# A change to a kernel

A Trainium2 kernel in raw Bass. Each change is traced through the code before it is run; then its result is given, and at the end why.

## The inputs

From the reference program:

~~~python
kernel_name = 'mk_gnn_preln_d4_gnn_r32_41ba97'
~~~

The reference program's inputs, by name, type and shape:

~~~text
x: float32 [3125, 128]
src: int32 [103125]
dst: int32 [103125]
edge_attr_64: float32 [103125, 64]
edge_type_100: int32 [103125]
L0_gnn_msg_w1: float32 [192, 128]
L0_gnn_msg_b1: float32 [128]
L0_gnn_msg_w2: float32 [128, 128]
L0_gnn_msg_b2: float32 [128]
L0_gnn_upd_w1: float32 [256, 128]
L0_gnn_upd_b1: float32 [128]
L0_gnn_upd_w2: float32 [128, 128]
L0_gnn_upd_b2: float32 [128]
L1_gnn_W: float32 [128, 128]
L1_gnn_attn: float32 [256]
L1_gnn_rel_emb: float32 [100, 1]
L2_gnn_W: float32 [128, 128]
L2_gnn_b: float32 [128]
L3_gnn_W_self: float32 [128, 128]
L3_gnn_b_self: float32 [128]
L3_gnn_W_neigh: float32 [128, 128]
L3_gnn_b_neigh: float32 [128]
~~~

## The kernel

This version passes the check below. Parts that the changes do not touch are left out, as marked.

~~~python
from contextlib import ExitStack
import concourse.bass as bass
from concourse import mybir
F32 = mybir.dt.float32
F16 = mybir.dt.float16
BF16 = mybir.dt.bfloat16
I32 = mybir.dt.int32
ALU = mybir.AluOpType
ACT = mybir.ActivationFunctionType
AX = mybir.AxisListType
ds = bass.ds
P = 128
D = 128
N = 3125
NT = -(-N // P)
# ... lines 16 to 18 left out
E = 103125
EC = -(-E // P)
ER = E - (P - 1) * EC
NREL = 100
BINS = NT * NT
ROW = D + 4
CH = 13
NCH = EC // CH
assert EC % (2 * CH) == 0
G = 4
RING = 8
BUFS = 4
SUMS = 4
LOOPS = ((E + BINS * P) // P + NT * (G - 1)) // G * G // (G * RING)
TT = LOOPS * RING * G
TCOL = -(-TT // P)
DUMMY = NT * P * NT
QP = 32
# ... lines 37 to 46 stand in the diff
BANK = 512
CUTS = [(a, min(a + BANK, NP)) for a in range(0, NP, BANK)]
INTERNAL = "Internal"
def back(i, k, n):
    return (i + (k - n) // RING if (k - n) // RING else i), (k - n) % RING
def loads(nc, engine, ap, top):
    return nc.values_load_multi_w_load_instructions(
        ap, engines=[engine], min_val=0, max_val=top,
        skip_runtime_bounds_check_because="the table counts bins: its values are in range by construction")[1]
class Chain:
    def __init__(self, eng, sem, count=None):
        self.eng, self.sem, self.value = eng, sem, [0] if count is None else count
    def __call__(self, ins):
        ins.then_inc(self.sem, 1)
        self.value[0] += 1
# ... lines 62 to 68 stand in the diff
    with ExitStack() as top:
        def tsb(name, shape, dt=F32):
            return top.enter_context(nc.sbuf_tensor(name, shape, dt))
        def sem(name):
            return top.enter_context(nc.semaphore(name))
# ... lines 74 to 88 left out
        S = tsb("S", [P, NT + 1, D + 1])
# ... lines 90 to 102 left out
        tmem = msb("tile_tables", [P, 3 * TT])
        tilei = tmem[0:1, :].bitcast(I32).rearrange("p (k t) -> p k t", k=3)
        keep = msb("keep", [P, TT])
# ... lines 106 to 110 left out
        with ExitStack() as srt:
            def sb(name, shape, dt=F32):
                return srt.enter_context(nc.sbuf_tensor(name, shape, dt))
# ... lines 114 to 124 left out
            zrow = sb("zrow", [P, BLK, ROW])
            s_cl = sem("padding_cleared")
            offs = sb("offs", [P, NT])
            incb = sb("incb", [P, BINS])
            kidx = sb("kidx", [P, 3, TCOL])
            cnt = sb("cnt", [NT, 8, NT])
# ... lines 131 to 145 stand in the diff
            s_st = sem("p_tables_stored")
            s_pn = sem("p_projected")
            s_pa = sem("p_parts_by_act")
            s_pp = sem("p_rests_by_dve")
            fullr = nc.dram_tensor("padding_tiles", [NT, WHOLE * (G - 1)], I32, kind=INTERNAL).ap()
            assert G == 4 and BINS % PADP == 0
            first_part, second_part, first_rest, third_part = ({} for _ in range(4))
            for n in range(NQ + 1):
# ... lines 154 to 162 stand in the diff
                NS = -(-EC // SUB)
                PW = P - 16
                def fb(name, shape, dt=F32):
                    return ctx.enter_context(nc.sbuf_tensor(name, shape, dt))
                raw = tmem[:, 0:3 * EC].bitcast(I32).rearrange("p (k c) -> p k c", k=3)
                hi = tmem[:, 3 * EC:5 * EC].bitcast(I32).rearrange("p (k c) -> p k c", k=2)
# ... lines 169 to 174 left out
                wraw = [fb("wraw%d" % k, [P, P]) for k in range(2)]
                wturn = fb("wturn", [P, 2, P])
                b2col = fb("b2col", [P, 1])
                at = fb("at", [P, 2])
                dcol = fb("dcol", [P, 3], I32)
                dcolf = fb("dcolf", [P, 3])
                iotam = fb("iotam", [P, 4, QP])
                iotaj = fb("iotaj", [P, 4, QP])
                sums25 = fb("sums25", [P, NT])
                same = fb("same", [P, P])
# ... lines 185 to 194 stand in the diff
                tp = ctx.enter_context(nc.psum_tensor("ln_tp0", [P, 2, BANK], F32))
                px = ctx.enter_context(nc.psum_tensor("pn_px", [P, 2, BANK], F32))
                wt = ctx.enter_context(nc.psum_tensor("w_tp", [P, 4, P], F32))
                s_ix = sem("p_indices")
                s_xl = sem("p_nodes")
                s_ld = sem("p_weights")
                s_pd = sem("p_padding")
                s_z = sem("p_zero_row")
# ... lines 203 to 213 left out
                def _(sp):
                    sp.wait_ge(s_pd, 4)
                    for k, a in enumerate((src, dst, et)):
                        row = (1, 0, 2)[k]
                        av = a[0:(P - 1) * EC].rearrange("(p c) -> p c", c=EC)
                        sp.dma_start(raw[0:PW, row, :], av[0:PW, :]).then_inc(s_ix, 16)
                        sp.dma_start(raw[PW:P - 1, row, :], av[PW:P - 1, :]).then_inc(s_ix, 16)
                        sp.dma_start(raw[P - 1:P, row, 0:ER], a[(P - 1) * EC:E].rearrange("(p c) -> p c", p=1)).then_inc(s_ix, 16)
# ... lines 222 to 228 left out
                    sp.dma_start(c1col[:], c1.rearrange("(d a) -> d a", a=1)).then_inc(s_ld, 16)
                    sp.dma_start(b2col[:], b2.rearrange("(d a) -> d a", a=1)).then_inc(s_ld, 16)
                    sp.dma_start(c2bc[:], c2.partition_broadcast(P)).then_inc(s_ld, 16)
                    sp.dma_start(b1bc[:], b1.partition_broadcast(P)).then_inc(s_ld, 16)
# ... lines 233 to 243 stand in the diff
                    act.dma_start(X[:, 0:NT - 1, :], x[0:(NT - 1) * P, :].rearrange("(t p) d -> p t d", p=P)).then_inc(s_xl, 16)
                    act.dma_start(X[0:NR, NT - 1, :], x[(NT - 1) * P:N, :]).then_inc(s_xl, 16)
                    act.wait_ge(s_z, 2)
                    for k in range(1, BLK // ZR):
                        nc.scalar.activation(zrow[:, k * ZR:(k + 1) * ZR, :], zrow[:, 0:ZR, :], ACT.Copy)
# ... lines 249 to 273 left out
                    for k, name in enumerate(("WsT", "WnT")):
# ... lines 275 to 281 left out
                    act.dma_start(rowinc.rearrange("(a b) -> a b", a=NT), cnt[:, 6, :]).then_inc(s_st, 16)
                    act.wait_ge(s_dv, 4)
                    act.dma_start(padr.rearrange("k (s d) -> s k d", s=NT), pout[:]).then_inc(s_st, 16)
                    act.dma_start(fullr, fout[:]).then_inc(s_st, 16)
                @block.gpsimd
                def _(pool):
                    def line(out, pattern, base=0, step=0):
                        return nc.gpsimd.iota(out, pattern=pattern, base=base, channel_multiplier=step,
                                              allow_small_or_imprecise_dtypes=True)
                    nc.gpsimd.memset(zrow[:, 0:ZR, :], 0.0).then_inc(s_z, 1)
                    pool.wait_ge(s_z, 1)
                    nc.gpsimd.memset(zrow[:, 0:ZR, D:D + 2], -1.0).then_inc(s_z, 1)
                    line(dcol[:, 0:1], [[0, 1]], step=1)
                    line(iotam[:], [[0, 4], [1, QP]])
                    line(iotaj[:], [[1, 4], [0, QP]])
                    line(iota25[:], [[1, NT]])
                    line(rep32[:], [[1, QP], [0, SUB]])
                    line(rep25[:], [[1, NT], [0, SUB]])
                    nc.gpsimd.memset(ident[:], 0.0).then_inc(s_z, 1)
                    pool.wait_ge(s_z, 3)
                    nc.gpsimd.affine_select(out=ident[:], in_=ident[:], compare_op=ALU.not_equal, fill=1.0, base=0,
                                            pattern=[[-1, P]], channel_multiplier=1)
                    nc.gpsimd.memset(runs[:], 0.0).then_inc(s_con, 1)
                    line(iota32[:], [[1, QP]])
                    line(edges[:], [[NT, NT]], base=NT)
# ... lines 307 to 318 stand in the diff
                                            pattern=[[1, P]], channel_multiplier=-1)
                    nc.gpsimd.tensor_copy(identh[:], ident[:]).then_inc(s_con, 1)
                    nc.gpsimd.memset(PN[:, NT, :, :], 0.0)
                    pool.wait_ge(s_ld, 16 * 19)
                    nc.gpsimd.memset(relt[:, 0:1], 0.0)
                @block.vector
                def _(dve):
                    link = Chain(dve, s_ch)
                    lnk = Chain(dve, s_ln["chain"])
                    def onehots(n):
# ... lines 329 to 332 left out
                        nc.vector.tensor_tensor(ohs[:, n % 2, :, 0:w], rep32[:, :, 0:w],
                                                tile[:, 1, c].unsqueeze(1).to_broadcast([P, QP, w]), ALU.is_equal)
                        nc.vector.tensor_tensor(ohd[:, n % 2, :, 0:w], rep25[:, :, 0:w],
                                                tile[:, 0, c].unsqueeze(1).to_broadcast([P, NT, w]),
                                                ALU.is_equal).then_inc(s_oh, 1)
                    nc.vector.memset(X[:, NT - 1, :], 0.0).then_inc(s_pd, 1)
                    nc.vector.memset(w1bb[:], 0.0).then_inc(s_pd, 1)
                    nc.vector.memset(raw[:, 2, ER:EC], 0).then_inc(s_pd, 1)
                    nc.vector.memset(raw[:, 0:2, ER:EC], NP - 1).then_inc(s_pd, 1)
                    nc.vector.memset(eps[:], EPS)
                    link(nc.vector.memset(ones[:], 1.0))
                    dve.wait_ge(s_xl, 32)
# ... lines 345 to 350 left out
                    dve.wait_ge(s_ix, 16 * 9)
                    link(nc.vector.tensor_single_scalar(hi[:], raw[:, 0:2, :], 7, ALU.logical_shift_right))
# ... lines 353 to 360 left out
                    link(nc.vector.tensor_single_scalar(raw[:, 0:2, :], raw[:, 0:2, :], P - 1, ALU.bitwise_and))
# ... lines 362 to 365 left out
                    nc.vector.scalar_tensor_tensor(binf[:], tile[:, 1, :], float(NT), tile[:, 0, :], ALU.mult, ALU.add)
                    dve.wait_ge(s_con, 2)
                    nc.vector.tensor_single_scalar(dcol[:, 1:2], dcol[:, 0:1], QP - 1, ALU.bitwise_and)
                    link(nc.vector.tensor_single_scalar(dcol[:, 2:3], dcol[:, 0:1], 5, ALU.logical_shift_right))
                    link(nc.vector.tensor_copy(dcolf[:], dcol[:]))
                    nc.vector.tensor_scalar(sums25[:], iota25[:], dcolf[:, 1:2], None, ALU.is_equal)
                    link(nc.vector.tensor_scalar(same[:], iotam[:].rearrange("p a b -> p (a b)"), dcolf[:, 1:2], None, ALU.is_equal))
# ... lines 373 to 375 left out
                    for d in range(NT):
                        v = runs[:].rearrange("p h (q d) -> p d (h q)", d=NT)[:, d, :]
                        last = nc.vector.tensor_tensor_scan(v, ones[:, 0:1].to_broadcast([P, 4 * NCH]), v, 0.0, ALU.mult, ALU.add)
                    last.then_inc(s_dv, 1)
# ... lines 380 to 386 stand in the diff
                    link(nc.vector.tensor_scalar(cnt[:, 7, 2:3], cnt[:, 3, NT - 1:NT], float(G - 1), None, ALU.add))
                    link(nc.vector.tensor_copy(cnti[:, 0, 0:1], cnt[:, 7, 2:3]))
                    link(nc.vector.tensor_single_scalar(cnti[:, 1, 0:1], cnti[:, 0, 0:1], -G, ALU.bitwise_and))
                    nc.vector.tensor_copy(cnt[:, 7, 0:1], cnti[:, 1, 0:1]).then_inc(s_dv, 1)
                    dve.wait_ge(s_tp, 2)
                    link(nc.vector.tensor_copy(cnt[:, 7, 1:2], wt[0:NT, 2, NT:NT + 1]))
                    link(nc.vector.tensor_scalar(cnt[:, 6, :], cnt[:, 3, :], cnt[:, 7, 1:2], None, ALU.add))
                    link(nc.vector.tensor_tensor(cnt[:, 3, :], cnt[:, 6, :], cnt[:, 2, :], ALU.subtract))
# ... lines 395 to 419 stand in the diff
                    dve.wait_ge(s_tp, 3)
                    nc.vector.tensor_copy(offs[:], wt[:, 3, 0:NT])
                @block.tensor
                def _(pe):
# ... lines 424 to 451 left out
                    nc.tensor.matmul(px[0:NT, 0, 2 * P:3 * P], b2col[:].to_broadcast([P, NT]), wl["u1b"][:], start=True,
# ... lines 453 to 456 left out
                    nc.tensor.matmul(wt[0:NT, 2, NT:NT + 1], later[0:NT, 0:NT], cnt[:, 7, 0:1], start=True, stop=True).then_inc(s_tp, 1)
                    pe.wait_ge(s_dv, 3)
                    nc.tensor.matmul(wt[:, 3, 0:NT], before[:], runs[:, NCH - 1, 3 * NT:4 * NT], start=True, stop=False)
                    nc.tensor.matmul(wt[:, 3, 0:NT], same[0:NT, :], cnt[:, 4, :], start=False, stop=True).then_inc(s_tp, 1)
            with ExitStack() as ctx:
# ... lines 462 to 470 left out
                BODIES = NCH // 2
# ... lines 472 to 475 left out
                rows = sb2("rows", [P, 2, CH, ROW])
# ... lines 477 to 483 left out
                posi = sb2("posi", [P, 2, CH], I32)
# ... lines 485 to 496 left out
                junk4 = unused[:, CH * P:CH * P + 4 * BINS].rearrange("p (j b) -> p j b", j=4)
                o = (CH * P + 4 * BINS) // 2 + 2
# ... lines 499 to 525 left out
                tili = sb2("tili", [P, 4, TCOL], I32)
                tilk = sb2("tilk", [P, TCOL])
                junk = sb2("junk", [P, 2 * TCOL])
                s_tc = sem("s_tile_chain")
                s_ts = sem("s_tiles_ready")
# ... lines 531 to 541 left out
                def load(eng, i, b, h):
                    c0 = (i * 2 + h) * CH
                    eav = ea[0:(P - 1) * EC, :].rearrange("(p c) d -> p c d", c=EC)
                    eng.dma_start(ef[0:PW, b, h, :, :], eav[0:PW, ds(c0, CH), :]).then_inc(s_row[b][h], 16)
                    eng.dma_start(ef[PW:P - 1, b, h, :, :], eav[PW:P - 1, ds(c0, CH), :]).then_inc(s_row[b][h], 16)
                def load_last(eng, i, b, h, n):
                    c0 = (P - 1) * EC + (i * 2 + h) * CH
# ... lines 549 to 565 stand in the diff
                        for b in range(2):
                            for h in range(2):
# ... lines 568 to 573 stand in the diff
                            load(sp, i, i % 2, h)
                            n = min(CH, ER - (i * 2 + h) * CH)
                            if n > 0:
# ... lines 577 to 582 stand in the diff
                    def first(g):
                        k = min(4, NT - 4 * g)
                        act.wait_ge(s_pn, g + 1)
                        nc.scalar.activation(PN[:, 4 * g:4 * g + k, 0, :], pe_q[:, g % 2, 0:k * P].rearrange("p (t d) -> p t d", d=D),
# ... lines 587 to 602 left out
                    def indices(i, h, first):
# ... lines 604 to 607 left out
                        nc.scalar.activation(rows[:, h, :, D:D + 2].rearrange("p c k -> p k c"),
                                             lo[:, :, ds((i * 2 + h) * CH, CH)], ACT.Copy)
                        nc.scalar.activation(rows[:, h, :, D + 2:D + 3].squeeze(2), relc[:, h, :], ACT.Copy).then_inc(s_idx, 1)
                    def step(i, first, final):
# ... lines 612 to 625 left out
                    step(0, True, False)
                    with act.Fori(1, BODIES - 1) as i:
                        step(i, False, False)
                    act.wait_ge(s_ts, 1)
                    act.dma_start(tilef.rearrange("(p j) -> p j", j=TCOL), tilk[:]).then_inc(s_to, 16)
                    act.dma_start(tiler.rearrange("k (p j) -> p k j", j=TCOL), tili[:, 0:3, :]).then_inc(s_to, 16)
                    step(BODIES - 1, False, True)
                    act.wait_ge(s_to, 32)
                    act.wait_ge(s_te, BODIES * PAIRS)
                    act.wait_ge(s_pos, 2 * BODIES)
                    act.dma_start(keep[:], tilef[0:TT].partition_broadcast(P)).then_inc(s_tl, 16)
                    for k in range(3):
                        act.dma_start(tilei[:, k, :], tiler[k:k + 1, 0:TT]).then_inc(s_tl, 16)
                    projected(BODIES - 1, PAIRS - 1)
# ... lines 640 to 646 left out
                def _(dve):
                    def begin(i, h, first):
                        n = i * 2 + h
                        c = ds(n * CH, CH)
# ... lines 651 to 657 left out
                        nc.vector.tensor_tensor(ohF[:, h, :, :], iota32[:].unsqueeze(1).to_broadcast([P, CH, QP]),
                                                tile[:, 1, c].unsqueeze(2).to_broadcast([P, CH, QP]), ALU.is_equal)
                        nc.vector.tensor_tensor(ohD[:, h, :, :], iota25[:].unsqueeze(1).to_broadcast([P, CH, NT]),
                                                tile[:, 0, c].unsqueeze(2).to_broadcast([P, CH, NT]), ALU.is_equal)
                        nc.vector.tensor_copy(loc[:, h, :], lo[:, 0, c])
                        for j in range(4):
                            b = slice(QP * j, QP * j + QP)
                            last = nc.vector.tensor_tensor(base[b, h, :, j, :], runs[b, ds(n, 1), :].rearrange("p a (q d) -> p (a q) d", d=NT),
                                                           offs[b, :].unsqueeze(1).to_broadcast([QP, 4, NT]), ALU.add)
                        last.then_inc(s_hv, 1)
                        dve.wait_ge(s_hv, n + 1)
                        for c in range(CH):
                            last = nc.vector.scalar_tensor_tensor(junkW[:, c, :], iotar[:], typc[:, h, c:c + 1], relt[:],
                                                                  ALU.is_equal, ALU.mult, accum_out=relc[:, h, c:c + 1])
                            if c in LOW:
                                a, b = LOW[c]
                                nc.vector.tensor_tensor(ohL[:, h, a:b, :], iotah[:].unsqueeze(1).to_broadcast([P, b - a, P]),
                                                        loc[:, h, a:b].unsqueeze(2).to_broadcast([P, b - a, P]), ALU.is_equal)
# ... lines 676 to 682 left out
                    def places(i, h):
                        n = i * 2 + h
                        for c in range(CH):
                            if c % 4 == 0:
                                dve.wait_ge(s_br, n * 4 + c // 4 + 1)
                            last = nc.vector.scalar_tensor_tensor(junkR[:, c, :], br[:, c // 4 % 2, c % 4, :], binc[:, h, c:c + 1],
                                                                  later[:], ALU.is_equal, ALU.mult, accum_out=rank[:, h, c:c + 1])
# ... lines 690 to 698 left out
                        nc.vector.scalar_tensor_tensor(posf[:, h, :], look[:, h, :], -1.0, rank[:, h, :], ALU.add,
                                                       ALU.subtract).then_inc(s_lc, 1)
                    link_t = Chain(dve, s_tc)
                    def tables(part):
# ... lines 703 to 711 stand in the diff
                                k, j = n // TCOL, n % TCOL
                                ins = nc.vector.tensor_scalar(junk4[:, j % 4, :], incb[:], kidx[:, k, j:j + 1], None, ALU.is_le,
                                                              ALU.add, accum_out=table[:, k, j:j + 1])
                                if j % 4 == 3:
                                    link(ins)
                            return
                        nc.vector.tensor_tensor(tilk[:], table[:, 0, :], table[:, 1, :], ALU.is_equal)
                        link(nc.vector.tensor_tensor(table[:, 2, :], table[:, 2, :], table[:, 1, :], ALU.is_equal))
# ... lines 720 to 723 left out
                        link(nc.vector.scalar_tensor_tensor(table[:, 1, :], table[:, 3, :], -float(NT), table[:, 1, :],
# ... lines 725 to 727 left out
                        nc.vector.scalar_tensor_tensor(junk[:, 0:TCOL], table[:, 3, :], float(P * NT), table[:, 1, :],
                                                       ALU.mult, ALU.add)
                        link(nc.vector.tensor_copy(tili[:, 2, :], kidx[:, 1, :]))
                        link(nc.vector.tensor_single_scalar(tili[:, 3, :], tili[:, 2, :], SUMS * G - 1, ALU.bitwise_and))
                        link(nc.vector.tensor_copy(table[:, 0, :], tili[:, 3, :]))
                        link(nc.vector.tensor_scalar(table[:, 0, :], table[:, 0, :], float(DUMMY), None, ALU.add))
                        link(nc.vector.tensor_tensor(junk[:, TCOL:2 * TCOL], table[:, 0, :], junk[:, 0:TCOL], ALU.subtract))
                        link(nc.vector.tensor_tensor(junk[:, TCOL:2 * TCOL], junk[:, TCOL:2 * TCOL], table[:, 2, :], ALU.mult))
                        nc.vector.tensor_tensor(tili[:, 2, :], junk[:, 0:TCOL], junk[:, TCOL:2 * TCOL], ALU.add).then_inc(s_ts, 1)
# ... lines 737 to 759 left out
                    with dve.Fori(2 + PIECES, BODIES) as i:
# ... lines 761 to 766 left out
                    positions(BODIES - 1, 1, False)
                    def rest(g):
# ... lines 769 to 772 left out
                        nc.vector.tensor_tensor(pr[:, g % 2, 0:k, :], pe_q[:, g % 2, 0:k * P].rearrange("p (t d) -> p t d", d=D),
                                                PN[:, 4 * g:4 * g + k, 0, :], ALU.subtract).then_inc(s_pp, 1)
                    def third(g):
                        k = min(4, NT - 4 * g)
                        dve.wait_ge(s_pa, second_part[g])
                        nc.vector.tensor_tensor(PN[:, 4 * g:4 * g + k, 2, :], pr[:, g % 2, 0:k, :], PN[:, 4 * g:4 * g + k, 1, :],
                                                ALU.subtract).then_inc(s_pp, 1)
                    for g in range(NQ + 1):
# ... lines 781 to 784 left out
                        if g == 0:
                            nc.vector.tensor_tensor(X[:], X[:], c2bc[:].unsqueeze(1).to_broadcast([P, NT, D]), ALU.add)
                @block.tensor
                def _(pe):
# ... lines 789 to 797 left out
                    def bin_rows(i, h, g, first):
# ... lines 799 to 801 left out
                        for c in range(4 * g, min(4 * g + 4, CH)):
                            last = nc.tensor.matmul(br[:, g % 2, c % 4, :], binh[:, h, c:c + 1].to_broadcast([P, P]), identh[:],
                                                    start=True, stop=True)
                        last.then_inc(s_br, 1)
                    def lookups(i, h, part, first):
                        n = i * 2 + h
                        if part == 0:
# ... lines 809 to 815 left out
                        for q in PARTS[part]:
# ... lines 817 to 820 left out
                        if part == 2:
# ... lines 822 to 828 left out
                    def step(i, m, b, first, final):
                        for q in range(PAIRS):
# ... lines 831 to 839 left out
                            if not (final and h):
# ... lines 841 to 845 left out
                                if r == 5:
                                    for part in range(3):
                                        lookups(*to, part, False)
# ... lines 849 to 851 left out
                    for part in range(3):
                        lookups(0, 0, part, True)
                    assert BODIES % 2
                    step(0, 0, 0, True, False)
                    step(1, 0, 1, False, False)
                    with pe.Fori(1, BODIES // 2) as m:
                        for b in range(2):
                            step(m * 2 + b, m, b, False, False)
                    step(BODIES - 1, BODIES // 2, 0, False, True)
                    project(BODIES - 1, PAIRS - 1, False)
                    pe.wait_ge(s_cq, BODIES * PAIRS)
                    for g in range(NQ):
# ... lines 864 to 866 left out
                        nc.tensor.matmul(pe_q[:, g % 2, 0:k * D].rearrange("p (t d) -> p t d", d=D), ones[0:1, :],
                                         b1bc[0:1, :].unsqueeze(1).to_broadcast([1, k, D]), start=True, stop=False, skip_group_check=True)
                        for t in range(4 * g, 4 * g + k):
                            o = (t % 4) * P
                            last = nc.tensor.matmul(pe_q[:, g % 2, o:o + D], HT[:, t * P:(t + 1) * P], wl["w1a"][:], start=False,
                                                    stop=True, skip_group_check=True)
                        last.then_inc(s_pn, 1)
# ... lines 874 to 910 stand in the diff
                            if c in (0, 4, 8):
                                pool.wait_ge(s_cq, i * PAIRS + NEED[h][c // 4])
                                pool.sem_inc(s_go, 1)
                            pool.indirect_dma_start(
                                sortd, bass.IndirectOffsetOnAxis(ap=posi[:, h, c:c + 1], axis=0),
                                rows[:, h, c, :], None).then_inc(s_sc[h], 16)
                    for i in range(BODIES):
                        step(i)
                    pool.wait_ge(s_cl, 16 * PIECES_OF_PADDING)
                    for h in range(2):
                        pool.wait_ge(s_sc[h], 16 * CH * BODIES)
        with ExitStack() as ctx:
            def sb(name, shape, dt=F32):
                return ctx.enter_context(nc.sbuf_tensor(name, shape, dt))
# ... lines 925 to 929 left out
            rt = sb("rt", [P, RING, G, ROW])
# ... lines 931 to 965 left out
            sv = sortd.rearrange("(m j p) w -> m p j w", p=P, j=2 * G)
            GROUPS = LOOPS * RING
            def load(eng, m, r):
                eng.dma_start(rt[:, 2 * r:2 * r + 2, :, :].rearrange("p k j w -> p (k j) w"),
                              sv[ds(m, 1)].squeeze(0)).then_inc(s_rt[r], 16)
            def load_freed(eng, i, k, final):
                if k % 2 == 0 and not (final and k):
# ... lines 973 to 977 left out
                    if k:
                        load(eng, (i + 1) * (RING // 2) + k // 2 - 1, k // 2 - 1)
                    else:
                        load(eng, i * (RING // 2) + RING // 2 - 1, RING // 2 - 1)
            @block.sync
            def _(sp):
                def step(i, k):
                    n = i * RING + k
                    rows = loads(nc, mybir.EngineType.SP, tilei[0:1, 2, ds(n * G, G)], DUMMY + SUMS * G - 1)
                    for j in range(G):
                        sp.wait_ge(s_acc, n * G + j + 1)
                        sp.dma_start(ar[:, ds(rows[j], P, NT), :].rearrange("a p c -> p a c"),
                                     acc[:, k % SUMS, j, :].rearrange("p (a c) -> p a c", a=2)).then_inc(s_w[k % SUMS], 16)
                for r in range(RING // 2):
                    load(sp, r, r)
                with sp.Fori(0, LOOPS) as i:
                    for k in range(RING):
                        step(i, k)
# ... lines 996 to 998 left out
            def _(pool):
                def onehots(i, k, first):
# ... lines 1001 to 1005 left out
                    for j in range(G - 1):
                        last = nc.gpsimd.tensor_scalar(ohs[:, k % BUFS, j, :], iota128[:], rt[:, k, j, D + 1:D + 2], None, ALU.is_equal)
# ... lines 1008 to 1023 left out
                with pool.Fori(1, LOOPS - 1) as i:
# ... lines 1025 to 1033 left out
            def _(act):
# ... lines 1035 to 1045 left out
                def step(i, k, first, final):
# ... lines 1047 to 1064 left out
                for k in range(RING):
                    step(0, k, True, False)
                with act.Fori(1, LOOPS - 1) as i:
                    for k in range(RING):
                        step(i, k, False, False)
                for k in range(RING):
                    step(LOOPS - 1, k, False, True)
                negative(LOOPS - 1, RING - 1, False)
            @block.tensor
            def _(pe):
# ... lines 1075 to 1083 left out
                def tiles(hid_of, pair_of, first):
                    if hid_of:
                        ih, kh = hid_of
                        nh = ih * RING + kh
                        dt = loads(nc, mybir.EngineType.PE, tilei[0:1, 0, ds(nh * G, G)], NT)
# ... lines 1089 to 1097 left out
                    for j in range(G):
# ... lines 1099 to 1107 left out
                        if hid_of:
                            for part in range(3):
                                last = nc.tensor.matmul(px[:, kh % 2, j, :], dT[:, kh % 2, j, :],
                                                        PN[:, ds(dt[j], 1), part, :].squeeze(1), start=(part == 0), stop=(part == 2))
# ... lines 1112 to 1122 left out
                def step(i, k, first):
# ... lines 1124 to 1129 left out
                for k in range(RING):
                    step(0, k, True)
                with pe.Fori(1, LOOPS) as i:
                    for k in range(RING):
                        step(i, k, False)
# ... lines 1135 to 1139 left out
            def _(dve):
                nc.vector.tensor_copy(iota16[:], iota128[:].unsqueeze(2).to_broadcast([P, P, G]))
# ... lines 1142 to 1146 left out
                def onehots(i, k, first):
# ... lines 1148 to 1151 left out
                    nc.vector.tensor_tensor(ohd4[:, k % BUFS, :, :], iota16[:], low16[:, k, :].unsqueeze(1).to_broadcast([P, P, G]),
                                            ALU.is_equal).then_inc(s_od, 1)
# ... lines 1154 to 1159 left out
                def collect(i, k, first, j):
# ... lines 1161 to 1169 left out
                    nc.vector.scalar_tensor_tensor(acc[:, k % SUMS, j, :], before,
                                                   keep[:, at:at + 1] if isinstance(at, int) else keep[:, ds(at, 1)],
                                                   pm[:, j // 2, j % 2, :], ALU.mult, ALU.add).then_inc(s_acc, 1)
                def place(i, k):
                    return loads(nc, mybir.EngineType.DVE, tilei[0:1, 1, ds((i * RING + k) * G, 1)], NT)[0]
                def sums(i, k, first, st):
# ... lines 1176 to 1179 left out
                    Sv = S[:, ds(st, 1), :].squeeze(1)
                    nc.vector.tensor_tensor(Sv, Sv, ps[:, k % 2, 0:D + 1], ALU.add).then_inc(s_sa, 1)
                def source_onehot(i, k, first):
# ... lines 1183 to 1186 left out
                    nc.vector.tensor_scalar(ohs[:, k % BUFS, G - 1, :], iota128[:], rt[:, k, G - 1, D + 1:D + 2], None,
                                            ALU.is_equal).then_inc(s_o3, 1)
                def step(i, k, first, final):
# ... lines 1190 to 1213 left out
                for k in range(RING):
                    step(0, k, True, False)
                with dve.Fori(1, LOOPS - 1) as i:
                    for k in range(RING):
                        step(i, k, False, False)
                for k in range(RING):
                    step(LOOPS - 1, k, False, True)
# ... lines 1221 to 1229 left out
        assert HALF[0][1] * P % BANK == 0
        with ExitStack() as lay:
# ... lines 1232 to 1237 left out
            assert NT % R == 0
# ... lines 1239 to 1241 left out
            with ExitStack() as ctx:
                def sb(name, shape, dt=F32):
                    return ctx.enter_context(nc.sbuf_tensor(name, shape, dt))
# ... lines 1245 to 1260 left out
                s_tc = sem("u_sums_copied")
# ... lines 1262 to 1287 left out
                def _(pool):
                    pool.wait_ge(s_od, 2)
                    for c in range(NC):
                        t = tiles(c)
                        k = len(t)
                        nc.gpsimd.tensor_tensor(ODt[:, t[0]:t[0] + k, :], OD[:].unsqueeze(1).to_broadcast([NT, k, P]),
                                                ident[0:NT, t[0]:t[0] + k].unsqueeze(2).to_broadcast([NT, k, P]),
# ... lines 1295 to 1297 left out
                def _(pe):
                    def turn(c):
                        if c >= 2:
                            pe.wait_ge(s_tc, c - 1)
# ... lines 1302 to 1304 left out
                    def hidden(c):
# ... lines 1306 to 1309 left out
                        pe.wait_ge(s_tc, c + 1)
# ... lines 1311 to 1335 left out
                    nc.tensor.transpose(hp[0:NT, 0:P], S[:, 0:NT, D:D + 1].squeeze(2), ident[:]).then_inc(s_od, 1)
# ... lines 1337 to 1356 left out
                def _(act):
                    nc.scalar.activation(c02[:], c1col[:], ACT.Copy, scale=0.2).then_inc(s_c, 1)
                    act.wait_ge(s_c, 1)
                    def copy(c):
# ... lines 1361 to 1364 left out
                        nc.scalar.activation(ST[:, c % 2, 0:b - a], tp[:, c % 2, 0:b - a], ACT.Copy).then_inc(s_tc, 1)
                    def part(c):
# ... lines 1367 to 1386 left out
                    part(0)
                    for c in range(NC + 2):
                        if c + 2 < NC:
                            copy(c + 2)
                        if c + 1 < NC:
                            part(c + 1)
# ... lines 1393 to 1397 left out
                def _(dve):
# ... lines 1399 to 1454 left out
                    nc.vector.tensor_scalar(ss[:, 2, :], ss[:, 0, :], mn[:, 0:1], None, ALU.subtract)
            with ExitStack() as ctx:
# ... lines 1457 to 1465 left out
                def _(sp):
                    def load(s, r):
                        sp.dma_start(ab[:, r, :, :], arv[0, ds(s, 1), :, :, :].squeeze(0)).then_inc(s_ld[r], 16)
                    with sp.Fori(1, NT // R) as i:
                        for r in range(R):
                            sp.wait_ge(s_un, ((i - 1) * R + r) * 2 + 2)
                            load(i * R + r, r)
                @block.scalar
                def _(act):
                    def step(i, first):
                        for r in range(R):
                            s = i * R + r
                            act.wait_ge(s_ld[r], i * 16 + 16)
                            for h, (a, b) in enumerate(HALF):
# ... lines 1480 to 1482 left out
                                nc.scalar.activation(un[:, a:b, :], ab[:, r, a:b, :], ACT.Relu, bias=ss[:, 2, ds(s, 1)],
                                                     scale=-BIG).then_inc(s_un, 1)
                    step(0, True)
                    with act.Fori(1, NT // R) as i:
                        step(i, False)
                @block.vector
                def _(dve):
                    def step(s, first):
                        for h, (a, b) in enumerate(HALF):
# ... lines 1492 to 1494 left out
                            nc.vector.scalar_tensor_tensor(MXv[:, a:b, :], un[:, a:b, :], ss[:, 2, ds(s, 1)], MXv[:, a:b, :],
                                                           ALU.subtract, ALU.min).then_inc(s_mx, 1)
# ... lines 1497 to 1502 left out
            with ExitStack() as ctx:
# ... lines 1504 to 1529 left out
                def _(dve):
# ... lines 1531 to 1541 left out
                    nc.vector.scalar_tensor_tensor(dm[:, NT:2 * NT], sd[:], 0.01, mc[:, 2, :], ALU.mult,
                                                   ALU.subtract).then_inc(s_m, 1)
# ... lines 1544 to 1556 left out
                def _(sp):
                    sp.dma_start(bbc[:], bb2.partition_broadcast(P)).then_inc(s_l, 16)
# ... lines 1559 to 1562 left out
                    sp.dma_start(RB[:].rearrange("p a n -> p (a n)"),
                                 nodes_row.rearrange("a n -> (a n)").partition_broadcast(P)).then_inc(s_b, 16)
                    sp.wait_ge(s_b, 32)
            with ExitStack() as ctx:
                def sb(name, shape, dt=F32):
                    return ctx.enter_context(nc.sbuf_tensor(name, shape, dt))
# ... lines 1569 to 1594 left out
                s_z = sem("w_zero")
# ... lines 1596 to 1670 left out
                def _(dve):
# ... lines 1672 to 1728 left out
                    nc.vector.memset(zb[:], 0.0).then_inc(s_z, 1)
# ... lines 1730 to 1758 left out
                def _(pe):
                    def clear(bank):
                        nc.tensor.matmul(num[:, bank, :], ones[0:1, :], zb[:], start=True, stop=False, skip_group_check=True)
# ... lines 1762 to 1809 left out
                    pe.wait_ge(s_z, 1)
# ... lines 1811 to 1901 left out
            def sb(name, shape, dt=F32):
                return ctx.enter_context(nc.sbuf_tensor(name, shape, dt))
# ... lines 1904 to 2028 left out
            def sb(name, shape, dt=F32):
                return ctx.enter_context(nc.sbuf_tensor(name, shape, dt))
# ... lines 2031 to 2130 left out
~~~

## The check

Each version is built for the chip and then run in the instruction-level simulator with its race detector on. The run must end, and the outputs must be finite and agree with the reference within bounds. A version can fail by a data race, a semaphore race, a deadlock, NaN or inf, wrong values, a read of memory that it has not written, or a refusal by the build. The simulator fills memory that was never written with NaN and refuses most reads of bytes that still belong to an earlier tile.

## Change 1, to the kernel above

~~~diff
--- before.py
+++ after.py
@@ -37,10 +37,8 @@
 ZR = 8
 BLK = 32
 WHOLE = P // BLK
-PARTS2 = (16, 8, 4, 2, 1)
-NPAD = WHOLE + len(PARTS2)
-EDGE = 1000
-FREE = 100
+NPAD = WHOLE
+LONG = 32
 PADP = 125
 BEYOND = 1048576.0
 EPS = 1e-5
@@ -62,7 +60,7 @@
         self.eng.wait_ge(self.sem, self.value[0])
 def build(nc, x, src, dst, ea, et, w1, b1, w2, b2, u1, c1, u2, c2,
           W1, attn, rel, W2, bb2, Ws, bs, Wn, bn, out):
-    sortd = nc.dram_tensor("sorted_rows", [TT * P, ROW], F32, kind=INTERNAL).ap()
+    sortd = nc.dram_tensor("sorted_rows", [(TT + LONG) * P, ROW], F32, kind=INTERNAL).ap()
     ar = nc.dram_tensor("count_matrices", [2, (NT + 1) * P * NT, P], F32, kind=INTERNAL).ap()
     rowinc = nc.dram_tensor("row_inc", [BINS], F32, kind=INTERNAL).ap()
     nodes_row = nc.dram_tensor("node_rows", [2, NP], F32, kind=INTERNAL).ap()
@@ -131,15 +129,16 @@
             pout = sb("pout", [NT, NPAD, NT], I32)
             fout = sb("fout", [NT, WHOLE * (G - 1)], I32)
             edges = sb("edges", [P, NT])
-            eight = sb("eight", [FREE, 2 * WHOLE])
             padi = sb("padi", [PADP, NPAD, BINS // PADP], I32)
             c2bc = sb("c2bc", [P, D])
             b1bc = sb("b1bc", [P, D])
             fulli = sb("fulli", [3 * NT, WHOLE], I32)
-            freei = sb("freei", [FREE, 2 * WHOLE], I32)
+            FREES = 2 * (ER // CH // 4 - 1)
+            assert FREES * LONG >= TT - E // P
+            freei = sb("freei", [1, FREES], I32)
+            strides = sb("strides", [1, FREES])
             s_zd = sem("rows_cleared")
             s_pi = sem("padding_in")
-            zv = sortd.rearrange("(n p k) w -> n p (k w)", p=P, k=ZR)
             tilef = nc.dram_tensor("tile_keeps", [TCOL * P], F32, kind=INTERNAL).ap()
             tiler = nc.dram_tensor("tile_rows", [3, TCOL * P], I32, kind=INTERNAL).ap()
             padr = nc.dram_tensor("padding_rows", [NPAD, BINS], I32, kind=INTERNAL).ap()
@@ -154,9 +153,6 @@
                 for k, (by_act, by_dve) in enumerate(((first_part, first_rest), (second_part, third_part))):
                     if 0 <= n - k < NQ:
                         by_act[n - k] = by_dve[n - k] = len(first_part) + len(second_part) + 1
-            BLIND = EDGE // ZR
-            assert EDGE - E // P <= FREE * 2 and EDGE % ZR == 0
-            CLEARED = 46
             with ExitStack() as ctx:
                 HS = 4
                 SUB = HS * CH
@@ -185,10 +181,8 @@
                 before = fb("before", [P, P])
                 cnti = fb("cnti", [NT, 2, NT], I32)
                 npad = fb("npad", [NT, NT], I32)
-                pmask = fb("pmask", [NT, 2 * len(PARTS2)], I32)
-                pbit = fb("pbit", [NT, 2 * len(PARTS2), NT], I32)
-                part = fb("part", [NT, len(PARTS2), NT])
                 pidx = fb("pidx", [NT, 2, NPAD, NT])
+                wholes = fb("wholes", [NT, 2, NT])
                 six = fb("six", [NT, WHOLE * (G - 1)])
                 fidx = fb("fidx", [NT, 3, WHOLE * (G - 1)])
                 hist = ctx.enter_context(nc.psum_tensor("hist", [P, 2, BANK], F32))
@@ -233,11 +227,6 @@
                     with nc.allow_non_contiguous_dma(reason="the attention vector as two columns"):
                         sp.dma_start(at[:], attn.rearrange("(a d) -> d a", a=2)).then_inc(s_ld, 16)
                     sp.dma_start(relt[:], rel.rearrange("r a -> a r").partition_broadcast(P).rearrange("p a r -> p (a r)")).then_inc(s_ld, 16)
-                    sp.wait_ge(s_z, 2)
-                    sp.wait_ge(s_xl, 32)
-                    sp.wait_ge(s_ix, 16 * 9)
-                    with sp.Fori(BLIND, BLIND + CLEARED) as n:
-                        sp.dma_start(zv[ds(n, 1)].squeeze(0), zrow[:, 0:ZR, :].rearrange("p k w -> p (k w)")).then_inc(s_zd, 16)
                 @block.scalar
                 def _(act):
                     act.wait_ge(s_pd, 1)
@@ -307,12 +296,9 @@
                     for k in range(3):
                         line(kidx[:, k, :], [[1, TCOL]], base=k - 1, step=TCOL)
                     line(six[:], [[1, WHOLE * (G - 1)]])
-                    line(eight[:], [[1, 2 * WHOLE]], step=2 * WHOLE)
+                    line(strides[:], [[LONG, FREES]])
                     line(iotar[:], [[1, NREL]])
                     line(iota128[:], [[1, P]])
-                    for k, size in enumerate(PARTS2):
-                        nc.gpsimd.memset(pmask[:, k:k + 1], size)
-                        nc.gpsimd.memset(pmask[:, len(PARTS2) + k:len(PARTS2) + k + 1], -size)
                     nc.gpsimd.memset(later[:], 1.0).then_inc(s_z, 1)
                     pool.wait_ge(s_z, 4)
                     nc.gpsimd.affine_select(out=later[:], in_=later[:], compare_op=ALU.is_gt, fill=0.0, base=0,
@@ -380,7 +366,9 @@
                     dve.wait_ge(s_tp, 1)
                     nc.vector.tensor_copy(cnt[:, 5, :], wt[0:NT, 2, 0:NT])
                     link(nc.vector.tensor_scalar(cnt[:, 2, :], wt[0:NT, 2, 0:NT], float(P - 1), float(P), ALU.add, ALU.max))
+                    nc.vector.tensor_copy(npad[:], cnt[:, 5, :])
                     link(nc.vector.tensor_copy(cnti[:, 0, :], cnt[:, 2, :]))
+                    nc.vector.tensor_single_scalar(npad[:], npad[:], 5, ALU.logical_shift_right)
                     link(nc.vector.tensor_single_scalar(cnti[:, 1, :], cnti[:, 0, :], 7, ALU.logical_shift_right))
                     link(nc.vector.tensor_copy(cnt[:, 2, :], cnti[:, 1, :]))
                     link(nc.vector.tensor_tensor_scan(cnt[:, 3, :], ones[0:NT, 0:NT], cnt[:, 2, :], 0.0, ALU.mult, ALU.add))
@@ -395,25 +383,16 @@
                     nc.vector.tensor_scalar(cnt[:, 4, :], cnt[:, 3, :], float(P), None, ALU.mult)
                     nc.vector.tensor_scalar(cnt[:, 0, :], cnt[:, 6, :], float(WHOLE), None, ALU.mult)
                     nc.vector.tensor_scalar(cnt[:, 7, 3:4], cnt[:, 6, NT - 1:NT], float(WHOLE), None, ALU.mult)
-                    link(nc.vector.scalar_tensor_tensor(npad[:], cnt[:, 2, :], float(P), cnt[:, 5, :], ALU.mult, ALU.subtract))
+                    link(nc.vector.tensor_copy(wholes[:, 0, :], npad[:]))
                     nc.vector.tensor_tensor(cnt[:, 6, NT - 1:NT], cnt[:, 7, 0:1], cnt[:, 7, 1:2], ALU.add).then_inc(s_dv, 1)
                     dve.wait_ge(s_dv, 3)
-                    few = [NT, 2 * len(PARTS2), NT]
-                    link(nc.vector.tensor_tensor(pbit[:], npad[:].unsqueeze(1).to_broadcast(few),
-                                                 pmask[:].unsqueeze(2).to_broadcast(few), ALU.bitwise_and))
                     nc.vector.tensor_scalar(cnt[:, 7, 4:5], cnt[:, 6, NT - 1:NT], float(WHOLE), None, ALU.mult)
-                    for k in range(WHOLE):
-                        nc.vector.tensor_scalar(pidx[:, 0, k, :], cnt[:, 0, :], float(k + 1), None, ALU.subtract)
-                        nc.vector.tensor_scalar(pidx[:, 1, k, :], npad[:], float(BLK * (k + 1)), BEYOND, ALU.is_lt, ALU.mult)
-                    nc.vector.tensor_scalar(pidx[:, 1, WHOLE:NPAD, :], pbit[:, 0:len(PARTS2), :], 0.0, BEYOND, ALU.is_equal, ALU.mult)
-                    for k, size in enumerate(PARTS2):
-                        last = nc.vector.tensor_scalar(part[:, k, :], pbit[:, len(PARTS2) + k, :], 1.0 / size, None, ALU.mult)
+                    link(nc.vector.scalar_tensor_tensor(wholes[:, 1, :], cnt[:, 3, :], float(WHOLE), wholes[:, 0, :], ALU.mult, ALU.add))
+                    for k in range(NPAD):
+                        nc.vector.tensor_scalar(pidx[:, 0, k, :], wholes[:, 1, :], float(k), None, ALU.add)
+                        last = nc.vector.scalar_tensor_tensor(pidx[:, 1, k, :], wholes[:, 1, :], float(k), cnt[:, 0, :], ALU.add, ALU.is_ge)
                     link(last)
-                    for k, size in enumerate(PARTS2):
-                        last = nc.vector.scalar_tensor_tensor(pidx[:, 0, WHOLE + k, :], cnt[:, 0, :], float(BLK // size), part[:, k, :],
-                                                              ALU.mult, ALU.subtract)
-                    link(last)
-                    nc.vector.tensor_tensor(pout[:], pidx[:, 0, :, :], pidx[:, 1, :, :], ALU.add)
+                    nc.vector.scalar_tensor_tensor(pout[:], pidx[:, 1, :, :], BEYOND, pidx[:, 0, :, :], ALU.mult, ALU.add)
                     link(nc.vector.tensor_scalar(fidx[:, 0, :], six[:], cnt[:, 7, 3:4], None, ALU.add))
                     link(nc.vector.tensor_scalar(fidx[:, 1, :], fidx[:, 0, :], cnt[:, 7, 4:5], BEYOND, ALU.is_ge, ALU.mult))
                     nc.vector.tensor_tensor(fout[:], fidx[:, 0, :], fidx[:, 1, :], ALU.add).then_inc(s_dv, 1)
@@ -549,17 +528,22 @@
                     eng.dma_start(ef[P - 1:P, b, h, 0:n, :], ea[ds(c0, n), :].unsqueeze(0)).then_inc(s_row[b][h], 16)
                 @block.sync
                 def _(sp):
-                    for b in range(2):
-                        for h in range(2):
-                            load(sp, b, b, h)
-                            load_last(sp, b, b, h, CH)
-                    with sp.Fori(BLIND + CLEARED, TT // ZR) as n:
-                        sp.dma_start(zv[ds(n, 1)].squeeze(0), zrow[:, 0:ZR, :].rearrange("p k w -> p (k w)")).then_inc(s_zd, 16)
+                    load(sp, 0, 0, 0)
+                    load_last(sp, 0, 0, 0, CH)
                     sp.wait_ge(s_st, 48)
-                    sp.dma_start(incb[:], rowinc.partition_broadcast(P)).then_inc(s_pi, 16)
                     with nc.allow_non_contiguous_dma(reason="five bins in each partition"):
                         sp.dma_start(padi[:], padr.rearrange("k (p c) -> p k c", p=PADP)).then_inc(s_pi, 16)
                         sp.dma_start(fulli[:], fullr.rearrange("s (j c) -> (s j) c", c=WHOLE)).then_inc(s_pi, 16)
+                    sp.dma_start(incb[:], rowinc.partition_broadcast(P)).then_inc(s_pi, 16)
+                    for b in range(2):
+                        for h in range(2):
+                            if b or h:
+                                load(sp, b, b, h)
+                                load_last(sp, b, b, h, CH)
+                    def clear_free(c):
+                        first = loads(nc, mybir.EngineType.SP, freei[0:1, ds(c, 1)], TT)[0]
+                        sp.dma_start(sortd[ds(first * P, LONG * P), :].rearrange("(p k) w -> p (k w)", k=LONG),
+                                     zrow[:, 0:LONG, :].rearrange("p k w -> p (k w)")).then_inc(s_zd, 16)
                     whole = ER // CH // 2
                     even = whole // 2 * 2
                     with sp.Fori(1, even // 2) as m:
@@ -568,6 +552,9 @@
                                 sp.wait_ge(s_te, (m * 2 + b - 2) * PAIRS + (MEET + 1, PAIRS)[h])
                                 load(sp, m * 2 + b, b, h)
                                 load_last(sp, m * 2 + b, b, h, CH)
+                                if h == 0:
+                                    sp.wait_ge(s_tc, 1)
+                                    clear_free(m * 2 + b - 2)
                     for i in range(even, BODIES):
                         for h in range(2):
                             sp.wait_ge(s_te, (i - 2) * PAIRS + (MEET + 1, PAIRS)[h])
@@ -577,6 +564,7 @@
                                 load_last(sp, i, i % 2, h, n)
                             else:
                                 load_last(sp, 0, i % 2, h, 1)
+                    sp.wait_ge(s_zd, 16 * FREES)
                 @block.scalar
                 def _(act):
                     act.wait_ge(s_pad, 1)
@@ -703,9 +691,8 @@
                         link = link_t
                         if part == 0:
                             dve.wait_ge(s_pi, 48)
-                            nc.vector.scalar_tensor_tensor(freei[:], incb[0:FREE, BINS - 1:BINS].to_broadcast([FREE, 2 * WHOLE]),
-                                                           float(WHOLE), eight[:],
-                                                           ALU.mult, ALU.add)
+                            link(nc.vector.tensor_scalar(freei[:], strides[:], incb[0:1, BINS - 1:BINS], float(TT),
+                                                         ALU.add, ALU.min))
                         if part < PIECES - 1:
                             w = 3 * TCOL // (PIECES - 1)
                             for n in range(part * w, part * w + w):
@@ -874,37 +861,32 @@
                 @block.gpsimd
                 def _(pool):
                     nc.gpsimd.memset(rows[:, :, :, D + 3:D + 4], 0.0).then_inc(s_pad, 1)
-                    pool.wait_ge(s_zd, 16 * (TT // ZR - BLIND))
                     def clear(index, parts, size):
                         spots = sortd.rearrange("(n s) w -> n (s w)", s=size)
                         pool.indirect_dma_start(
                             spots, bass.IndirectOffsetOnAxis(ap=index, axis=0),
                             zrow[0:parts, 0:size, :].rearrange("p k w -> p (k w)"), None,
-                            bounds_check=EDGE * P // size - 1, oob_is_err=False).then_inc(s_cl, 16)
+                            bounds_check=TT * P // size - 1, oob_is_err=False).then_inc(s_cl, 16)
+                    COLS = BINS // PADP
+                    PIECES_OF_PADDING = NPAD * COLS + WHOLE
+                    AFTER = 4
+                    assert AFTER + PIECES_OF_PADDING - COLS < 2 * BODIES
                     def padding(n):
                         if n < NPAD * COLS:
-                            k, c = n // COLS, n % COLS
-                            clear(padi[:, k, c:c + 1], PADP, BLK if k < WHOLE else PARTS2[k - WHOLE])
-                        elif n < NPAD * COLS + WHOLE:
+                            clear(padi[:, n // COLS, n % COLS:n % COLS + 1], PADP, BLK)
+                        else:
                             c = n - NPAD * COLS
                             clear(fulli[:, c:c + 1], 3 * NT, BLK)
-                        else:
-                            c = n - NPAD * COLS - WHOLE
-                            clear(freei[:, c:c + 1], FREE, BLK)
-                    COLS = BINS // PADP
-                    PIECES_OF_PADDING = NPAD * COLS + 3 * WHOLE
-                    AFTER = 4
-                    assert AFTER + PIECES_OF_PADDING < 2 * BODIES
+                    pool.wait_ge(s_pi, 48)
+                    for n in range(COLS):
+                        padding(n)
+                    pool.wait_ge(s_cl, 16 * COLS)
                     def step(i):
                         for k in range(K):
                             h, c = k // CH, k % CH
                             if c == 0:
-                                n = i * 2 + h - AFTER
-                                if n == 0:
-                                    pool.wait_ge(s_pi, 48)
-                                if n == NPAD * COLS + WHOLE:
-                                    pool.wait_ge(s_ts, 1)
-                                if 0 <= n < PIECES_OF_PADDING:
+                                n = i * 2 + h - AFTER + COLS
+                                if COLS <= n < PIECES_OF_PADDING:
                                     padding(n)
                                 pool.wait_ge(s_idx, i * 2 + h + 1)
                                 pool.wait_ge(s_pos, i * 2 + h + 1)
~~~

### Trace

**1. Hunks in order.**
- Constants: `PARTS2`, `EDGE` and `FREE` go, `NPAD = WHOLE` (4), `LONG = 32`.
- `sortd` grows by `LONG * P` rows.
- `eight` goes. `freei` becomes [1, FREES] int32, and `strides` [1, FREES] fp32 is new.
- `zv` and both SP clearing loops go.
- `wholes` replaces `pmask`, `pbit` and `part`. `npad`, `pidx` and `pout` are computed anew.
- SP in the second block reorders its loads, adds `clear_free` on `s_zd`, waits on `s_tc`, and ends with `wait_ge(s_zd, 16 * FREES)`.
- `tables(0)` links the `freei` write.
- Pool drops its `s_zd` wait, clears 5 pieces first, and spreads the rest over the steps.

**2. Numbers.**
- NT = 25, BINS = 625, EC = 806, ER = 103125 - 127*806 = 763, NCH = 62, BODIES = 31.
- TT: 183125//128 = 1430, plus 75 is 1505, rounded to 1504; LOOPS = 47, TT = 1504, TCOL = 12.
- FREES = 2*(58//4 - 1) = 26. The assert holds: 832 >= 1504 - 805 = 699.
- `sortd` has 1536 tiles. `sv` divides it by 8 tiles into 192 entries, of which 188 are read. Blocks of 32 rows also divide it.

**3. Are the new padding indices right?**
- `npad` is copied from `cnt[:, 5, :]`. The following linked copy is a later instruction on the same in-order engine, and its semaphore is waited for before the shift by 5. Later links cover the shift before `wholes[:, 0, :]` reads it.
- `wholes[:, 1, :]` = first tile*4 + count>>5. `cnt[:, 0, :]` is the end tile*4, taken before the last column of `cnt[:, 6, :]` is overwritten.
- Count 165: tiles 2, blocks 5, 6, 7 are cleared, and k = 3 gives block 8 = end, so BEYOND is added. Count 0: one tile, blocks 0 to 3. Count 128: block 4 = end, nothing cleared. Four entries always suffice.
- `link(last)` stands before `pout` reads both halves. Operands are SBUF tensors of one shape with immediates, ordinary for VectorE.

**4. Block k = 0 may hold real rows (165 & 31 = 5). Can the clear erase them?** Pool runs `padding(0..4)` and then `pool.wait_ge(s_cl, 16 * COLS)` before the first scatter. The full count of 80 means all five have landed. Blocks k >= 1 hold only padding. That closes the overlap.

**5. Padding counts.** PIECES_OF_PADDING = 4*5 + 4 = 24. In `step`, n = i*2 + h + 1 and starts at 5: i*2+h = 4 gives 5, and 22 gives 23, the last. The assert is 4 + 24 - 5 = 23 < 62. The final `s_cl` wait is 384 = 16*24. The `fulli` pieces keep their path. `s_pi` gets 16 from each of `padi`, `fulli` and `incb`; both waiters ask for 48, so no partial mixture can satisfy them.

**6. The free tail: who writes `freei`, and when is it read?** Pool writes `strides` in the first block. DVE waits `s_pi` >= 48, writes `freei` = min(32*c + total, 1504), and increments `s_tc` through `link`. That is the first printed use of `link_t`, and SP waits `s_tc` >= 1 before `loads`. The scalar `incb[0:1, 624:625]` is one fp32 value on partition 0, a legal pointer scalar. `zrow` was filled in the first block.

**7. Trips.** whole = 29, even = 28, so m runs 1..13. First trip m = 1, b = 0 gives c = 0; middle m = 7, b = 1 gives 13; last m = 13, b = 1 gives 25. That is 26 increments, and the closing wait for 416 matches. The largest start, tile 1504, plus 32 is 1536, exactly the end of `sortd`; nothing is out of bounds.

**8. Could the `s_tc` wait close a cycle?** At body 2 SP has issued the h = 0 load and withholds h = 1 until `tables(0)`. Bodies 0 and 1 are already loaded, and `s_pi` needs no later SP work. Where `tables(0)` stands in the DVE steps is left out (lines 737 to 759), so no deadlock can be shown.

**9. Do the tail clears cover every unscattered tile?** Total is at least 805, and 805 + 832 = 1637 > 1504. Starts are 32 tiles apart and each DMA clears 32, so [total, 1504) is covered. Tiles below the total belong to bins or to `fulli`. No unwritten row reaches the next phase.

**10. Do two tail clears touch the same bytes?**
- For any input the unclamped start at c = 22 is at least 805 + 704 = 1509, so c = 22, 23, 24 and 25 all give 1504: each writes tiles [1504, 1536).
- With an estimated two tiles for most bins and rounding to four per row, total is near 1276. Then c = 7 starts at 1500 and covers [1500, 1532), and c = 8..25 all write [1504, 1536).
- The old tail used distinct block indices, `eight` plus an offset, and a bounds check dropped the excess, so nothing repeated. Clamping replaces dropping with repeated writes.

**11. Does anything order c = 22 and c = 23?** Between them SP waits on `s_te`, which counts PE work, and passes `sp.wait_ge(s_tc, 1)` at once. `s_zd` is incremented by each clear and waited on only after the loops. Both DMAs are on SP's queue, but the Trainium skill's page "DMA: Bandwidth & Descriptors" says that one queue starts descriptors in order without ordering their completed writes, and that the completion semaphore is the ordering available. Time between issues is not an ordering. The bytes are equal and never read, so values survive, yet this is an unordered write after write in DRAM. The kernel elsewhere gives its dummy rows `SUMS * G` different places.

**12. Scatters beside the tail clears.** Pool's scatters target rows below the total and the SP clears lie at or above it, so real addresses are disjoint. The old `pool.wait_ge(s_zd, ...)` is gone, and only disjointness separates the two queues. That suffices for actual bytes.

**13. Weighing.** Indices, counts and coverage hold. The fault is the clamp: at least four clears name one DRAM region with no wait on `s_zd` between them, for every input. Values should come out right, so a failure would be reported as a race. The remaining doubt is whether the detector treats DMAs of one queue as ordered. The forecast is a data race on the spare tiles of `sortd`.

Verdict before the run: it fails with a data race (chance of passing: 42 in 100).

### Result

The version failed with a data race.

~~~text
RaceCondition: Single-core race (core 0)
WRITE(sorted_rows) without proper synchronization with prior op WRITE(sorted_rows) that updates rows_cleared to 128, but this WRITE only waited on rows_cleared >= 112. Both are SDMA packets (numbered per (queue, engine) ring, over the whole run, in the order their producers registered them): prior is packets on HWDGE queue of SP (qSPDynamicHW) engines 0,1,2,3,4,5,6,7,8,9,10,11,12,13,14,15 (#95 on engine 0); current is packets on HWDGE queue of SP (qSPDynamicHW) engines 0,1,2,3,4,5,6,7,8,9,10,11,12,13,14,15 (#102 on engine 0): the two DMAs spray these bytes over their engines differently (or th [cut]
Prior Instruction I-1486 :  SP DMACopy out=[dt.float32@sorted_rows_set:R[SP_tmp_1484][[4224, 128], [1, 4224]], R64[SP_bcreg1_lo:SP_bcreg1_hi]] in=[dt.float32@zrow_set:[[4224, 128], [1, 4224]], R64[SP_bcreg1_lo:SP_bcreg1_hi]] queue=qSPDynamicHW mode=Copy oob_is_err=True cce_op=AluOpType.bypass single_packet=False ant_dge_precooked=True  update:S[rows_cleared]+=16
Current Instruction I-1417 :  SP DMACopy out=[dt.float32@sorted_rows_set:R[SP_tmp_1415][[4224, 128], [1, 4224]], R64[SP_bcreg1_lo:SP_bcreg1_hi]] in=[dt.float32@zrow_set:[[4224, 128], [1, 4224]], R64[SP_bcreg1_lo:SP_bcreg1_hi]] queue=qSPDynamicHW mode=Copy oob_is_err=True cce_op=AluOpType.bypass single_packet=False ant_dge_precooked=True  update:S[rows_cleared]+=16
~~~

## Trying a fix

Steps 10 and 11 found it. `rows_cleared` 128 is the eighth clear, c = 7, from I-1486; I-1417 is c = 8, covered only to 112. Their shifted starts spray shared bytes over engines differently. Each clear needs `s_zd` at 16 times c first; the message is cut.

~~~diff
--- before.py
+++ after.py
@@ -542,4 +542,5 @@
                                 load_last(sp, b, b, h, CH)
                     def clear_free(c):
+                        sp.wait_ge(s_zd, c * 16)
                         first = loads(nc, mybir.EngineType.SP, freei[0:1, ds(c, 1)], TT)[0]
                         sp.dma_start(sortd[ds(first * P, LONG * P), :].rearrange("(p k) w -> p (k w)", k=LONG),
~~~

Before clear c, exactly c clears have been issued, so a wait for 16 * c needs all of them landed and orders every overlap, clamped or partial. The first wait is for 0, and the closing 416 stays. Earlier clears depend on nothing later, so no cycle arises. What remains is a fault hidden behind this one, such as the new padding clears against the scatters, or a wrong value; the indices recounted in the trace make that less likely. Chance of passing: 87 in 100.

The patched version passed the check.

The patched version passed the check; it was not run on a chip. The pass confirms that the wait orders the reported overlap and closes no cycle. On these inputs the check found no further fault, in the new padding clears or in the values. The patch cures the fault with more order than needed: clears that start below the clamp and share no bytes also wait, so no two tail clears are in flight together.

## Why change 1 failed

The deciding rule, from the skill's DMA page, is that nothing orders writes across engines; within one ring a later write is not ordered after an earlier write either. An overlap of c = 7 and c = 8 with different starts needs a total above 1248 and below 1280; totals are multiples of four, so 1252 to 1276. Before the change the tail's block indices were distinct and a bounds check dropped the excess. By the code a chip would not be harmed (not run): the clears write the same constant.

The trace in hindsight. The forecast was right. Steps 10 and 11 decided it and hold. Step 11 tested the identical ranges of c = 22 and 23, while the message names c = 7 and 8. That this pair overlaps in part is inferred from its clause on the spray, since the total is not printed and the clause is cut; step 10's "[1500, 1532)" had worked out such an overlap from an estimated total. Step 13's doubt is settled for this case: one queue is no order where the spray differs. Whether identical ranges alone would be reported stays open. Step 8 rested on left-out lines, and the run reached the eighth clear, so the first `s_tc` wait did not block.

To carry over. When a clamp replaces a dropped out-of-range index for DMA writes, work out which clamped starts overlap each other or the last unclamped one. Then look for a completion wait between those DMAs, even if both carry the same bytes on one queue.
